# Deeper gather ring staged in the late rows of the split adjacency, plus an unrolled attention loop with folded leaky-ReLU and bias

A Trainium2 kernel in raw Bass, reviewed for correctness before it was run.

## The reference

~~~python
import numpy as np
import jax
import jax.numpy as jnp
def _softmax(x, axis=-1):
    return jax.nn.softmax(x, axis=axis)
def _gelu(x):
    return jax.nn.gelu(x, approximate=True)
def _silu(x):
    return jax.nn.silu(x)
def _sigmoid(x):
    return jax.nn.sigmoid(x)
def _layernorm(x, axis=-1, eps=1e-05):
    m = jnp.mean(x, axis=axis, keepdims=True)
    v = jnp.var(x, axis=axis, keepdims=True)
    return (x - m) / jnp.sqrt(v + eps)
def _scatter_add(tgt, idx, src, axis=0):
    return tgt.at[idx].add(src)
def _segment_sum(src, seg, n):
    return jax.ops.segment_sum(src, seg, n)
kernel_name = 'mk_adj_resnorm_d1_adj_r2_5f6a17'
def setup_inputs(seed: int=0):
    np.random.seed(seed)
    _w = jnp.asarray
    def _rec_inputs():
        import jax
        import jax.numpy as jnp
        _gk = jax.random.key(seed)
        x = -9.806e-05 + 1 * jax.random.normal(jax.random.fold_in(_gk, 1), (2048, 128), jnp.float32)
        _a = jax.random.bernoulli(jax.random.fold_in(_gk, 2), 0.00195312, (2048, 2048))
        _a = jnp.logical_or(_a, jnp.swapaxes(_a, -1, -2))
        _a = jnp.logical_or(_a, jnp.eye(2048, dtype=bool))
        _af = _a.astype(jnp.float32)
        _af = _af * jax.random.uniform(jax.random.fold_in(_gk, 3), (2048, 2048), jnp.float32, 0.05, 1)
        adj = _af
        return (x, adj)
    x, adj = _rec_inputs()
    def _L0_gnn_setup():
        import jax, jax.numpy as jnp
        import numpy as np
        N_NODE = 2048
        N_FEA_IN = 128
        N_FEA_OUT = 128
        key = jax.random.key(seed)
        k_x, k_a, k_w, k_att = jax.random.split(key, 4)
        stdv_w = 1.0 / np.sqrt(N_FEA_OUT)
        stdv_a = 1.0 / np.sqrt(2 * N_FEA_OUT)
        X = jax.random.normal(k_x, (N_NODE, N_FEA_IN), dtype=jnp.float32)
        A = jax.random.uniform(k_a, (N_NODE, N_NODE), dtype=jnp.float32)
        W = jax.random.uniform(k_w, (N_FEA_IN, N_FEA_OUT), minval=-stdv_w, maxval=stdv_w, dtype=jnp.float32)
        a = jax.random.uniform(k_att, (1, 2 * N_FEA_OUT), minval=-stdv_a, maxval=stdv_a, dtype=jnp.float32)
        return {'X': X, 'A': A, 'W': W, 'a': a}
    _L0_gnn_all = _L0_gnn_setup()
    _L0_gnn_in = {k: v for k, v in _L0_gnn_all.items() if k in ('W', 'a')}
    del _L0_gnn_all
    return {'x': x, 'adj': adj, 'L0_gnn_W': _L0_gnn_in['W'], 'L0_gnn_a': _L0_gnn_in['a']}
def reference(x, adj, L0_gnn_W, L0_gnn_a):
    import jax
    import jax.numpy as jnp
    def _L0_gnn_ref(X, A, W, a):
        import jax, jax.numpy as jnp
        import numpy as np
        N_NODE = 2048
        N_FEA_IN = 128
        N_FEA_OUT = 128
        XW = jnp.matmul(X, W)
        f = W.shape[1]
        s_col = jnp.matmul(XW, a[0, :f])
        s_row = jnp.matmul(XW, a[0, f:])
        Z1 = jax.nn.leaky_relu(s_row[:, None] + s_col[None, :], negative_slope=0.01)
        den = jnp.exp(Z1)
        num = jnp.matmul(A, den)
        att = jnp.where(num != 0, den / jnp.where(num != 0, num, 1.0), 0.0)
        H = jnp.matmul(A, jnp.matmul(att, XW))
        return H
    x = _layernorm(x + _L0_gnn_ref(x, adj, L0_gnn_W, L0_gnn_a), axis=-1)
    return x
_drawn_inputs = setup_inputs
def setup_inputs(seed=0):
    import zlib
    import numpy as np
    out = dict(_drawn_inputs(seed))
    spreads = {}
    factors = {}
    for name, (base, spread) in spreads.items():
        noise = np.random.default_rng([zlib.crc32(name.encode()), seed]).standard_normal(out[name].shape)
        drawn = base * np.exp(spread * noise) if base else spread * noise
        out[name] = jnp.asarray(drawn.astype(out[name].dtype))
    for name, factor in factors.items():
        out[name] = (out[name] * factor).astype(out[name].dtype)
    return out
~~~

## The kernel before

This version passed the check below.

Parts that the change does not touch are left out, as marked.

~~~python
import concourse.bass as bass
from concourse import mybir
from contextlib import ExitStack
import numpy as np
P = 128
W = 512
FEAT = 128
SLOPE = 0.01
EPS = 1e-5
TINY = 1e-18
NODES = 2048
NB = NODES // P
NS = 2 * NB - 1
BATCH = tuple((s, min(s + NB // 2, NS)) for s in range(0, NS, NB // 2))
CROW = 4
STAIR = 8
XWG = 6
LOS = 4
R = 96
DSCALE = 8 * float(np.log(2.0))
def constants():
    q = np.arange(P)
    b = (q % 32) // NB
    cols = [np.where(b == 0, 1.0, SLOPE), np.where(b == 0, q % NB, -(q % NB)), 1.0 - b, -1.0 * b]
    rows = np.concatenate([np.arange(NB) + NB - 1.0, np.arange(NS) * 1.0, np.arange(NB) * P, np.arange(NB) * P + P - 1.0])
    cst = np.concatenate([np.stack(cols, 1), np.broadcast_to(rows, (P, rows.size))], 1).astype(np.float32)
    before = (q[:, None] < q[None, :]).astype(np.float32)
    ids = np.stack(np.broadcast_arrays(np.arange(NB)[None, :], q[:, None]), 2).astype(np.float32)
    return cst, before, ids
def graph_attention_layernorm(nc, xT, x, adjT, w, wT, a2, cst, before, ids, out):
    F32 = mybir.dt.float32
    F16 = mybir.dt.float16
    BF16 = mybir.dt.bfloat16
    I32 = mybir.dt.int32
    U32 = mybir.dt.uint32
    ALU = mybir.AluOpType
    ACT = mybir.ActivationFunctionType
    AX = mybir.AxisListType
    N = NODES
    NC = N // W
    NP2 = NB // 2
    H = N // 2
    NG = 3
    ctx = ExitStack()
    with ctx:
        def sb(name, shape, dt=F32):
            return ctx.enter_context(nc.sbuf_tensor(name, shape, dt))
        def sem(name):
            return ctx.enter_context(nc.semaphore(name))
        def dram(name, shape, dt=F32):
            return nc.dram_tensor(name, shape, dt, kind="Internal").ap()
# ... lines 52 to 56 left out
        D = sb("D", [P, 2, NS, P], F16)
# ... lines 58 to 61 left out
        E = sb("E", [P, 2, NB, R], F16)
        rcol = sb("rcol", [P, NB])
        ccol = sb("ccol", [P, NB])
        rs = sb("rs", [P, NB])
        cs = sb("cs", [P, NB])
        rank = sb("rank", [P, 2, NB])
        ranku = sb("ranku", [P, NB], U32)
        rest = sb("rest", [P, NB])
        perm = sb("perm", [P, 2, 3, NB], U32)
        onesb = sb("onesb", [P, 1], BF16)
        rslot = sb("rslot", [P, NS])
        cstt = sb("cstt", [P, 4 + NB + NS + 2 * NB])
        ident = sb("ident", [P, P])
        a2s = sb("a2s", [P, 2])
        xwp = sb("xwp", [P, 2, FEAT])
        split = sb("split", [P, 2, NB], U32)
        incl = sb("incl", [P, NB * NB])
        place = sb("place", [P, 2, NB])
        grp = sb("grp", [P, NB])
        sc = sb("sc", [P, 8])
        t16 = sb("t16", [P, 4, NB])
        eexp = sb("eexp", [P, 2, NB])
        steps = sb("steps", [P, 2, NS])
        lohi = sb("lohi", [P, 2, NB], I32)
        jk = sb("jk", [P, NS], I32)
        mask = sb("mask", [P, NB])
        epst = sb("epst", [P, 2])
        stats = sb("stats", [P, NB, 6])
        mv = sb("mv", [P, NB, 2])
        rstd = sb("rstd", [P, NB])
        cj = sb("cj", [P, 2])
        z16 = sb("z16", [P, P], F16)
        xTs = tmp
        wTs = stage[:, N:N + FEAT]
        ws = stage[:, N + FEAT:N + 2 * FEAT]
        wa = stage[:, N + 2 * FEAT:N + 4 * FEAT].rearrange("p (i q) -> p i q", i=2)
        vals = xws[:, 0:5 * NB].bitcast(BF16).rearrange("p (i b v) -> p i b v", i=2, v=5)
        sorted5 = xws[:, 128:128 + 10 * NB].rearrange("p (i v b) -> p i v b", i=2, v=5)
        tie = xws[:, 384:384 + 3 * P // 2].bitcast(BF16).rearrange("p (i q) -> p i q", i=3)
        tri = xws[:, 640:640 + P]
        idt = xws[:, 768:768 + 2 * NB].rearrange("p (b v) -> p b v", v=2)
        less = xws[:, 800:864].bitcast(BF16)
        ones16 = xws[:, 864:928].bitcast(BF16)
        cmp3 = xws[:, 1024:1024 + NB * NB].rearrange("p (j b) -> p j b", j=NB)
        spread = xws[:, 1536:1536 + NB * NB]
        onesr = xws[:, 1792:1792 + P]
        flags = [D[:, :, :, :].rearrange("p a s j -> p (a s j)")[:, i * N:(i + 1) * N].bitcast(BF16) for i in range(3)]
        lowhot = flags[0].rearrange("p (b j) -> p b j", b=NB)
        hot = flags[2][:, 0:NB * NB]
        hot3 = hot.rearrange("p (m j) -> p m j", m=NB)
        highhot = flags[2][:, NB * NB:2 * NB * NB].rearrange("p (b h) -> p b h", b=NB)
        moved = flags[1][:, 0:NB * 5 * NB].rearrange("p (b v h) -> p b v h", b=NB, v=5)
        ramp16 = wgt
        st = [stage[:, g * H:(g + 1) * H] for g in range(NG)]
        q_t = [crow[:, 0:W], crow[:, W:2 * W]]
        lz_t = [crow[:, 2 * W:3 * W], crow[:, 3 * W:4 * W]]
        L_t = [tmp[:, i * W:(i + 1) * W] for i in range(NC)]
        att = [stage[:, (2 + i) * W:(3 + i) * W] for i in range(4)]
        BT = rrow
        Bn = crow
        Bs = xws
        B16 = D[:, :, 0:NB, :]
        HT = rrow
        xs = stage[:, 0:N]
        y = crow[:, :].rearrange("p (b f) -> p b f", b=NB)
        d_xw = dram("d_xw", [N, FEAT])
        d_b = dram("d_b", [N, FEAT])
        ps = ctx.enter_context(nc.psum_tensor("ps", [P, 8, W], F32))
        num = [ps[:, c, :] for c in range(NC)]
        bt = [ps[:, NC + c, :] for c in range(NC)]
        names = """in_w in_x in_c p_wa wa_sb p_row p_col r_even r_odd row_c rcol_sb ccol_sb p_xw xw_sb xw_out
            const ramp flags flags_used ranked_sb hots p_place perm_r perm_c thr hot p_pre cmax crow_t crow_sb
            slots_ready mask_ready g0 g1 g2 hi_done lo_dve lo_pool e_zero e_ready p_sums sums_hi sums_sb
            m_ready e_exp v d_z d_lz d_exp d_lo w_exp w_m w_hi w_lo xws_in cj_ready num_ready q_ready
            lz_ready sq_done ln_done sub_done exp_done att_ready bt_added xwp_ready bt_sb b_t b_sb b_out
            b_in0 b_in1 bhi_done blo_done ht ht_sb h_t x_in var std y_ready stored""".split()
        S = {n: sem(n) for n in names}
        block = ctx.enter_context(nc.Block())
        def wait_lo(engine, n):
            engine.wait_ge(S["lo_dve"], n + 1 - (n + 1) // LOS)
            if n + 1 >= LOS:
                engine.wait_ge(S["lo_pool"], (n + 1) // LOS)
        def batch(i):
            s0, s1 = BATCH[i]
            o = (i % 2) * (N // 2)
            return (tmp[:, o:o + (s1 - s0) * P], [D[:, d, s0:s1, :].rearrange("p s j -> p (s j)") for d in range(2)], s1)
        @block.sync
        def _(sp):
            sp.dma_start(wTs[:, :], wT).then_inc(S["in_w"], 16)
# ... lines 151 to 157 left out
            sp.dma_start(d_xw.rearrange("(b p) f -> p b f", p=P), stage[:, 0:N].rearrange("p (b f) -> p b f", b=NB)
                         ).then_inc(S["xw_out"], 16)
            sp.wait_ge(S["bt_added"], NB * NC)
            sp.dma_start(xs.rearrange("p (b f) -> p b f", b=NB), x.rearrange("(b p) f -> p b f", p=P)).then_inc(S["x_in"], 16)
            sp.wait_ge(S["b_out"], 16 * NB)
            for g in range(2):
                sp.dma_start(Bs[:, g * N // 2:(g + 1) * N // 2].rearrange("p (b f) -> p b f", b=NB // 2),
# ... lines 165 to 171 left out
        def _(pool):
            nc.gpsimd.memset(ident[:, :], 1.0).then_inc(S["const"], 1)
            nc.gpsimd.memset(epst[:, 0:1], EPS).then_inc(S["const"], 1)
            nc.gpsimd.memset(epst[:, 1:2], TINY).then_inc(S["const"], 1)
            nc.gpsimd.memset(E[:, :, :, :], 0.0).then_inc(S["e_zero"], 1)
            pool.wait_ge(S["const"], 3)
            nc.gpsimd.affine_select(out=ident[:, :], in_=ident[:, :], compare_op=ALU.is_equal, fill=0.0, base=0,
                                    pattern=[[-1, P]], channel_multiplier=1).then_inc(S["const"], 1)
            nc.gpsimd.iota(ramp16[:, :], pattern=[[1, N]], base=0, channel_multiplier=0,
                           allow_small_or_imprecise_dtypes=True).then_inc(S["ramp"], 1)
            nc.gpsimd.memset(onesb[:, :], 1.0).then_inc(S["const"], 1)
            pool.wait_ge(S["perm_r"], 1)
            pool.wait_ge(S["xw_out"], 16)
            rows = adjT.rearrange("k (h i) -> (k h) i", h=2)
            def fetch(n):
                b, h = divmod(n, 2)
                if n >= NG:
                    wait_lo(pool, n - NG)
                nc.gpsimd.indirect_dma_start(
                    out=st[n % NG], out_offset=None, in_=rows,
                    in_offset=bass.IndirectOffsetOnAxis(ap=perm[:, 0, h, b:b + 1], axis=0)).then_inc(S[f"g{n % NG}"], 16)
            for n in range(NG):
                fetch(n)
            for n in range(2 * NB):
                b, h = divmod(n, 2)
                if n % LOS == LOS - 1:
                    pool.wait_ge(S["hi_done"], n + 1)
                    nc.gpsimd.tensor_tensor(Alo[:, b, h * H:(h + 1) * H], st[n % NG], Ahi[:, b, h * H:(h + 1) * H],
                                            ALU.subtract).then_inc(S["lo_pool"], 1)
                if n + NG < 2 * NB:
                    fetch(n + NG)
                if n == STAIR + 1:
                    pool.wait_ge(S["mask_ready"], 1)
                    pool.wait_ge(S["w_exp"], 1)
                    w3 = tmp[0:R, :].rearrange("p (b j) -> p b j", b=NB)
                    nc.gpsimd.tensor_tensor(w3, w3, mask[0:R, :].unsqueeze(2).to_broadcast([R, NB, P]), ALU.mult
                                            ).then_inc(S["w_m"], 1)
                if n == XWG:
                    pool.wait_ge(S["perm_c"], 1)
                if XWG <= n < XWG + NB:
                    for b in range(n - XWG, n - XWG + 1):
                        nc.gpsimd.indirect_dma_start(
                            out=xws[:, b * FEAT:(b + 1) * FEAT], out_offset=None, in_=d_xw,
                            in_offset=bass.IndirectOffsetOnAxis(ap=perm[:, 1, 2, b:b + 1], axis=0)).then_inc(S["xws_in"], 16)
            pool.wait_ge(S["d_z"], NS)
            def pair(J0, first):
                for u in range(2):
                    for c in range(NC):
                        t = (J0 + u) * NC + c
                        if c == 0:
                            if not first:
                                pool.wait_ge(S["q_ready"], t - NC)
                            nc.gpsimd.tensor_copy(cj[:, u:u + 1], cs[:, bass.ds(J0 + u, 1)]).then_inc(S["cj_ready"], 1)
                            pool.wait_ge(S["cj_ready"], J0 + u + 1)
                        if not (first and u == 0 and c < 2):
                            pool.wait_ge(S["lz_ready"], t - 1)
                        nc.gpsimd.tensor_tensor(q_t[c % 2], rrow[:, c * W:(c + 1) * W],
                                                cj[:, u:u + 1].to_broadcast([P, W]), ALU.add).then_inc(S["q_ready"], 1)
            pair(0, True)
            with pool.Fori(1, NP2) as p:
                pair(2 * p, False)
            for b in range(NB):
                if b % 4 == 0:
                    pool.wait_ge(S["b_sb"], b // 4 + 1)
                nc.gpsimd.indirect_dma_start(
                    out=d_b, out_offset=bass.IndirectOffsetOnAxis(ap=ranku[:, b:b + 1], axis=0),
                    in_=Bn[:, b * FEAT:(b + 1) * FEAT], in_offset=None).then_inc(S["b_out"], 16)
        def transpose_back(pe, c):
            pe.wait_ge(S["ht_sb"], c + 1)
# ... lines 241 to 244 left out
        def _(pe):
            pe.wait_ge(S["in_w"], 32)
            nc.tensor.matmul(bt[0][:, 0:2], wTs[:, :], a2s[:, :], start=True, stop=True).then_inc(S["p_wa"], 1)
            pe.wait_ge(S["in_x"], 32)
            pe.wait_ge(S["wa_sb"], 1)
            pe.wait_ge(S["const"], 4)
            for i in (1, 0):
# ... lines 252 to 254 left out
                for c in range(NC):
                    nc.tensor.matmul(num[c], wa[:, i, :], xTs[:, c * W:(c + 1) * W], start=True, stop=True).then_inc(S["p_row"], 1)
                if i == 0:
                    pe.wait_ge(S["row_c"], 1)
                for b in range(NB):
                    if i and b % 4 == 0:
                        h, c = divmod(b // 4, 2)
                        pe.wait_ge(S["r_odd"] if c else S["r_even"], h + 1)
                    mm = nc.tensor.transpose(bt[2 + i][:, 32 * b:32 * b + 32], (rrow if i else crow)[0:32, b * P:(b + 1) * P],
                                             ident[0:32, 0:32])
# ... lines 265 to 270 left out
            for b in range(NB):
# ... lines 272 to 276 left out
                nc.tensor.matmul(bt[0][:, b:b + 1], tie[:, b % 3, :], onesb[:, :], start=False, stop=(b == NB - 1),
                                 skip_group_check=True).then_inc(S["flags_used"], 1)
            def place_sorted(i):
                pe.wait_ge(S["hots"], i + 1)
# ... lines 281 to 285 left out
            pe.wait_ge(S["perm_r"], 1)
            nc.tensor.matmul(bt[0][:, 0:NB], onesr[0:1, :], rs[0:1, :], start=True, stop=True).then_inc(S["thr"], 1)
            pe.wait_ge(S["hot"], 1)
            nc.tensor.matmul(bt[2][:, 0:NB * NB], less[:, :], hot[:, :], start=True, stop=True)
            nc.tensor.matmul(bt[3][:, 0:NB * NB], ones16[:, :], hot[:, :], start=True, stop=True).then_inc(S["p_pre"], 1)
            pe.wait_ge(S["xw_sb"], 1)
            for n in range(2 * NB):
# ... lines 293 to 300 left out
                if n == 0:
                    pe.wait_ge(S["e_ready"], 2)
                b, h = divmod(n, 2)
                wait_lo(pe, n)
                for c in (2 * h, 2 * h + 1):
                    for i, (e, a) in enumerate(((0, Ahi), (0, Alo), (1, Ahi))):
                        mm = nc.tensor.matmul(ps[0:R, c, :], E[:, e, b, :], a[:, b, c * W:(c + 1) * W],
                                              start=(b == 0 and i == 0), stop=(b == NB - 1 and i == 2))
                if b == NB - 1:
                    mm.then_inc(S["p_sums"], 1)
            def add_bt(J, u, c, first, last):
                t = J * NC + c
                if c == 0:
                    pe.wait_ge(S["xwp_ready"], J + 1)
                pe.wait_ge(S["att_ready"], t + 1)
                nc.tensor.matmul(bt[c], xwp[:, u, :], att[c], start=first, stop=last).then_inc(S["bt_added"], 1)
            pe.wait_ge(S["w_lo"], 1)
            pe.wait_ge(S["d_lo"], len(BATCH))
            LAG = 3
            def ends_of(J):
                return (pe.value_load(lohi[0:1, 0, bass.ds(J, 1)], min_val=0, max_val=NB - 1),
                        pe.value_load(lohi[0:1, 1, bass.ds(J, 1)], min_val=1, max_val=NB))
            def pair(J0, first, last):
                for u in range(2):
                    J = J0 + u
                    if u == 0:
                        lo, hi1 = ends_of(J)
                    else:
                        lo, hi1 = lo_next, hi1_next
                    for c in range(NC):
                        if u == 0 and c == NC - 1:
                            lo_next, hi1_next = ends_of(J + 1)
                        t = J * NC + c
                        if first and u == 0:
                            pe.wait_ge(S["sums_sb"], c + 1)
                        else:
                            pe.wait_ge(S["att_ready"], t - NC + 1)
                        nc.tensor.matmul(num[c], wgt[0:R, bass.ds(J * P, P)], sums[0:R, c * W:(c + 1) * W],
                                         start=True, stop=False, skip_group_check=True)
                        with pe.Fori(lo, hi1) as k:
                            slot = J + (NB - 1) - k
                            for i, (d, a) in enumerate(((0, Ahi), (0, Alo), (1, Ahi))):
                                nc.tensor.matmul(num[c], D[:, d, bass.ds(slot, 1), :], a[:, bass.ds(k, 1), c * W:(c + 1) * W],
                                                 start=False, stop=(i == 2), skip_group_check=True)
                        nc.tensor.matmul(num[c][:, 0:1], z16[:, :], z16[:, 0:1], start=False, stop=True,
                                         skip_group_check=True).then_inc(S["num_ready"], 1)
                        if not (first and u == 0 and c < LAG):
                            pu, pc = divmod(u * NC + c - LAG, NC)
                            add_bt(J0 + pu, pu % 2, pc, first and pu == 0, last and pu == 1)
            pair(0, True, False)
            with pe.Fori(1, NP2 - 1) as p:
                pair(2 * p, False, False)
            pair(NB - 2, False, True)
            def transpose_b(c):
                pe.wait_ge(S["bt_sb"], c + 1)
                for b in range(4 * c, 4 * c + 4):
                    mm = nc.tensor.transpose(num[c][:, (b % 4) * P:(b % 4 + 1) * P], BT[:, b * P:(b + 1) * P], ident[:, :])
                mm.then_inc(S["b_t"], 1)
            for c in range(NC - LAG, NC):
                add_bt(NB - 1, 1, c, False, True)
                transpose_b(c - 1)
            transpose_b(NC - 1)
            for c in range(NC):
                for k in range(NB):
                    if c == 0 and k % (NB // 2) == 0:
                        pe.wait_ge(S["blo_done"], k // (NB // 2) + 1)
                    for i, (d, a) in enumerate(((0, Ahi), (0, Alo), (1, Ahi))):
                        mm = nc.tensor.matmul(bt[c], B16[:, d, k, :], a[:, k, c * W:(c + 1) * W],
                                              start=(k == 0 and i == 0), stop=(k == NB - 1 and i == 2))
                mm.then_inc(S["ht"], 1)
                if c:
# ... lines 372 to 374 left out
        def _(act):
            nc.scalar.preload_act_table_set("natural_log_exp_and_others")
            for c in (0, 2):
                act.wait_ge(S["p_row"], c + 1)
                nc.scalar.copy(rrow[:, c * W:(c + 1) * W], num[c]).then_inc(S["r_even"], 1)
            act.wait_ge(S["p_row"], 2 * NC)
            nc.scalar.copy(crow[:, :], ps[:, 0:4, :].rearrange("p c w -> p (c w)")).then_inc(S["row_c"], 1)
            act.wait_ge(S["p_xw"], 1)
            nc.scalar.copy(stage[:, 0:N], ps[:, 0:4, :].rearrange("p c w -> p (c w)")).then_inc(S["xw_sb"], 1)
            act.wait_ge(S["m_ready"], 1)
            nc.scalar.activation(eexp[:, 0, :], rs[:, :], ACT.Exp, bias=sc[:, 0:1]).then_inc(S["e_exp"], 1)
            nc.scalar.activation(eexp[:, 1, :], rs[:, :], ACT.Exp, bias=sc[:, 1:2], scale=SLOPE).then_inc(S["e_exp"], 1)
            for n in range(2 * NB):
                b, h = divmod(n, 2)
                act.wait_ge(S[f"g{n % NG}"], 16 * (n // NG + 1))
                nc.scalar.copy(Ahi[:, b, h * H:(h + 1) * H], st[n % NG]).then_inc(S["hi_done"], 1)
                if n == CROW:
                    act.wait_ge(S["cmax"], 1)
                    act.wait_ge(S["crow_t"], 1)
                    nc.scalar.copy(crow[:, :], ps[:, 4:8, :].rearrange("p c w -> p (c w)")).then_inc(S["crow_sb"], 1)
                if n == STAIR + 1:
                    act.wait_ge(S["slots_ready"], 1)
                    nc.scalar.activation(tmp[0:R, :], crow[0:R, :], ACT.Exp, bias=sc[0:R, 6:7], scale=cstt[0:R, 0:1]
                                         ).then_inc(S["w_exp"], 1)
                    jc = nc.values_load_multi_w_load_instructions(
                        jk[0:1, :], engines=[mybir.EngineType.Activation], min_val=0, max_val=(NB - 1) * P,
                        skip_runtime_bounds_check_because="a multiple of 128 below N")[1]
                if n == STAIR + 2:
                    act.wait_ge(S["w_m"], 1)
                    nc.scalar.copy(wgt[0:R, :], tmp[0:R, :]).then_inc(S["w_hi"], 1)
                for i in range(len(BATCH)):
                    z, _, s1 = batch(i)
                    if n == STAIR + 3 + 2 * i:
                        if i == 0:
                            act.wait_ge(S["w_lo"], 1)
                        if i >= 2:
                            act.wait_ge(S["d_lo"], i - 1)
                        for s in range(BATCH[i][0], s1):
                            o = (s - BATCH[i][0]) * P
                            nc.scalar.activation(z[:, o:o + P], crow[:, bass.ds(jc[s], P)], ACT.Identity, bias=rslot[:, s:s + 1]
                                                 ).then_inc(S["d_z"], 1)
                    if n == STAIR + 4 + 2 * i:
                        act.wait_ge(S["d_lz"], i + 1)
                        nc.scalar.activation(z, z, ACT.Exp, bias=sc[:, 5:6]).then_inc(S["d_exp"], 1)
            for c in range(NC):
                act.wait_ge(S["p_sums"], c // 2 + 1)
                nc.scalar.copy(sums[0:R, c * W:(c + 1) * W], ps[0:R, c, :]).then_inc(S["sums_hi"], 1)
            act.wait_ge(S["xws_in"], 16 * NB)
            act.wait_ge(S["d_lo"], len(BATCH))
            def exp_of(t, c):
                act.wait_ge(S["sub_done"], t + 1)
                nc.scalar.activation(L_t[c], L_t[c], ACT.Exp, bias=sc[:, 4:5]).then_inc(S["exp_done"], 1)
            def pair(J0, first):
                for u in range(2):
                    J = J0 + u
                    for c in range(NC):
                        t = J * NC + c
                        if c == 0:
                            if not first:
                                act.wait_ge(S["bt_added"], (J - 1) * NC)
                            nc.scalar.copy(xwp[:, u, :], xws[:, bass.ds(J * FEAT, FEAT)]).then_inc(S["xwp_ready"], 1)
                        act.wait_ge(S["num_ready"], t + 1)
                        if not (first and u == 0):
                            act.wait_ge(S["att_ready"], t - NC + 1)
                        nc.scalar.activation(L_t[c], num[c], ACT.Square, scale=1.0 / 256).then_inc(S["sq_done"], 1)
                        act.wait_ge(S["sq_done"], t + 1)
                        nc.scalar.activation(L_t[c], L_t[c], ACT.Ln, bias=epst[:, 1:2]).then_inc(S["ln_done"], 1)
                        if not (first and u == 0 and c == 0):
                            exp_of(t - 1, (c - 1) % NC)
            pair(0, True)
            with act.Fori(1, NP2) as p:
                pair(2 * p, False)
            exp_of(NB * NC - 1, NC - 1)
            def b_out(c):
                act.wait_ge(S["b_t"], c + 1)
                nc.scalar.activation(Bn[:, c * W:(c + 1) * W], num[c], ACT.Identity).then_inc(S["b_sb"], 1)
            for c in range(NC):
                act.wait_ge(S["bt_added"], (NB - 1) * NC + c + 1)
                nc.scalar.activation(BT[:, c * W:(c + 1) * W], bt[c], ACT.Identity).then_inc(S["bt_sb"], 1)
                if c:
                    b_out(c - 1)
            b_out(NC - 1)
            for g in range(2):
                act.wait_ge(S[f"b_in{g}"], 16)
                nc.scalar.copy(B16[:, 0, g * NB // 2:(g + 1) * NB // 2, :].rearrange("p b f -> p (b f)"),
                               Bs[:, g * N // 2:(g + 1) * N // 2]).then_inc(S["bhi_done"], 1)
            for c in range(NC):
                act.wait_ge(S["ht"], c + 1)
                nc.scalar.copy(HT[:, c * W:(c + 1) * W], bt[c]).then_inc(S["ht_sb"], 1)
            for c in range(NC):
                act.wait_ge(S["var"], c + 1)
                nc.scalar.activation(rstd[:, 4 * c:4 * c + 4], mv[:, 4 * c:4 * c + 4, 1], ACT.Sqrt, bias=epst[:, 0:1]
                                     ).then_inc(S["std"], 1)
        @block.vector
        def _(dve):
# ... lines 470 to 474 left out
            V = nc.vector
            dve.wait_ge(S["p_wa"], 1)
            V.tensor_copy(wa[:, :, :], bt[0][:, 0:2].unsqueeze(2).to_broadcast([P, 2, P])).then_inc(S["wa_sb"], 1)
            for c in (1, 3):
                dve.wait_ge(S["p_row"], c + 1)
                V.tensor_copy(rrow[:, c * W:(c + 1) * W], num[c]).then_inc(S["r_odd"], 1)
            dve.wait_ge(S["in_c"], 48)
            link(V.memset(z16[:, :], 0.0))
            def values(i, col):
                link(V.tensor_copy(vals[:, i, :, 0:2], idt[:, :, :]))
                link(V.tensor_copy(vals[:, i, :, 2], col[:, :]))
                link(V.tensor_tensor(rest[:, :], col[:, :], vals[:, i, :, 2], ALU.subtract))
                link(V.tensor_copy(vals[:, i, :, 3], rest[:, :]))
                link(V.tensor_tensor(rest[:, :], rest[:, :], vals[:, i, :, 3], ALU.subtract))
                link(V.tensor_copy(vals[:, i, :, 4], rest[:, :]))
            def rank_step(b):
# ... lines 491 to 511 left out
            def fetch_places(i, out_col, done):
# ... lines 513 to 519 left out
                link(V.tensor_tensor(rest[:, :], s5[:, 3, :], s5[:, 4, :], ALU.add))
                V.tensor_tensor(out_col[:, :], rest[:, :], s5[:, 2, :], ALU.add).then_inc(S[done], 1)
                dve.wait_ge(S[done], 1)
            dve.wait_ge(S["p_col"], 1)
            V.tensor_copy(rcol[:, :], bt[3][:, 0:W:W // NB]).then_inc(S["rcol_sb"], 1)
            dve.wait_ge(S["rcol_sb"], 1)
            dve.wait_ge(S["r_even"], 2)
# ... lines 527 to 535 left out
            dve.wait_ge(S["p_col"], 2)
            V.tensor_copy(ccol[:, :], bt[2][:, 0:W:W // NB]).then_inc(S["ccol_sb"], 1)
            V.tensor_reduce(sc[:, 2:3], crow[:, :], AX.X, ALU.max).then_inc(S["cmax"], 1)
            dve.wait_ge(S["flags_used"], NB)
            link(V.tensor_copy(ranku[:, :], bt[0][:, 0:NB]))
# ... lines 541 to 546 left out
            link(V.tensor_scalar(sc[:, 0:1], sc[:, 7:8], -1.0, None, ALU.mult))
            V.tensor_scalar(sc[:, 1:2], sc[:, 7:8], -SLOPE, None, ALU.mult).then_inc(S["m_ready"], 1)
            link(V.tensor_tensor(cmp3, ccol[:, :].unsqueeze(2).to_broadcast([P, NB, NB]),
                                 bt[0][:, 0:NB].unsqueeze(1).to_broadcast([P, NB, NB]), ALU.add))
# ... lines 551 to 553 left out
            V.tensor_tensor(hot3, grp[:, :].unsqueeze(1).to_broadcast([P, NB, NB]),
                            ramp16[:, 0:NB].unsqueeze(2).to_broadcast([P, NB, NB]), ALU.is_equal).then_inc(S["hot"], 1)
            dve.wait_ge(S["p_pre"], 1)
            link(V.tensor_tensor_scan(incl[:, :], onesr[:, 0:1].to_broadcast([P, NB * NB]), bt[3][:, 0:NB * NB], 0.0, ALU.mult, ALU.add))
# ... lines 558 to 561 left out
            mark_places(1, split[:, 0, :])
            dve.wait_ge(S["e_exp"], 2)
            dve.wait_ge(S["e_zero"], 1)
            Ef = [E[:, d, :, :].rearrange("p b r -> p (b r)") for d in range(2)]
            for d in range(2):
                for g in range(3):
                    for br in range(2):
# ... lines 569 to 572 left out
                        else:
                            i = V.tensor_tensor(dst, eexp[:, br, :], Ef[0][:, o:o + (R + 1) * (NB - 1) + 1:R + 1], ALU.subtract)
                i.then_inc(S["e_ready"], 1)
                dve.wait_ge(S["e_ready"], d + 1)
            def staircase():
                rmax = sc[:, 7:8]
# ... lines 579 to 595 left out
                link(V.scalar_tensor_tensor(t16[:, 2, :], hi, cstt[:, 3:4], t16[:, 2, :], ALU.mult, ALU.add))
                V.tensor_scalar(mask[:, :], t16[:, 2, :], cstt[:, 1:2], None, ALU.is_gt).then_inc(S["mask_ready"], 1)
                dve.wait_ge(S["mask_ready"], 1)
            def staircase_slots():
                lo = t16[:, 0, :]
# ... lines 601 to 613 left out
                link(V.tensor_tensor(s3, s3, rs[:, :].unsqueeze(1).to_broadcast([P, NS, NB]), ALU.mult))
                V.tensor_reduce(rslot[:, :], s3, AX.X, ALU.add).then_inc(S["slots_ready"], 1)
            def leaky_relu(i):
                z, _, s1 = batch(i)
                dve.wait_ge(S["d_z"], s1)
                V.scalar_tensor_tensor(z, z, SLOPE, z, ALU.mult, ALU.max).then_inc(S["d_lz"], 1)
            def den_halves(i):
                z, (hi16, lo16), _ = batch(i)
                dve.wait_ge(S["d_exp"], i + 1)
                link(V.tensor_copy(hi16, z))
                V.tensor_tensor(lo16, z, hi16, ALU.subtract).then_inc(S["d_lo"], 1)
            for n in range(2 * NB):
                if n == 2:
# ... lines 627 to 631 left out
                if n == STAIR + 3:
                    dve.wait_ge(S["w_hi"], 1)
                    V.tensor_tensor(wgt[64:R, :], tmp[64:R, :], wgt[64:R, :], ALU.subtract).then_inc(S["w_lo"], 1)
                for i in range(len(BATCH)):
                    if n == STAIR + 4 + 2 * i:
                        leaky_relu(i)
                    if n == STAIR + 5 + 2 * i:
                        den_halves(i)
                if n % LOS < LOS - 1:
                    b, h = divmod(n, 2)
                    dve.wait_ge(S["hi_done"], n + 1)
                    V.tensor_tensor(Alo[:, b, h * H:(h + 1) * H], st[n % NG], Ahi[:, b, h * H:(h + 1) * H],
                                    ALU.subtract).then_inc(S["lo_dve"], 1)
            for c in range(NC):
                dve.wait_ge(S["sums_hi"], c + 1)
                V.tensor_tensor(sums[32:64, c * W:(c + 1) * W], ps[32:64, c, :], sums[32:64, c * W:(c + 1) * W],
                                ALU.subtract).then_inc(S["sums_sb"], 1)
            def att_of(t, c, first):
                dve.wait_ge(S["exp_done"], t + 1)
                if not first:
                    dve.wait_ge(S["bt_added"], t - NC + 1)
                V.scalar_tensor_tensor(att[c], num[c], 1.0 / 256, L_t[c], ALU.mult, ALU.mult).then_inc(S["att_ready"], 1)
            def pair(J0, first):
                for u in range(2):
                    J = J0 + u
                    for c in range(NC):
                        t = J * NC + c
                        dve.wait_ge(S["q_ready"], t + 1)
                        if not (first and u == 0 and c < 2):
                            dve.wait_ge(S["sub_done"], t - 1)
                        V.scalar_tensor_tensor(lz_t[c % 2], q_t[c % 2], SLOPE, q_t[c % 2], ALU.mult, ALU.max).then_inc(S["lz_ready"], 1)
                        dve.wait_ge(S["lz_ready"], t + 1)
                        dve.wait_ge(S["ln_done"], t + 1)
                        V.tensor_tensor(L_t[c], lz_t[c % 2], L_t[c], ALU.subtract).then_inc(S["sub_done"], 1)
                        if not (first and u == 0 and c == 0):
                            att_of(t - 1, (c - 1) % NC, first and (u == 0 or c == 0))
            pair(0, True)
            with dve.Fori(1, NP2) as p:
                pair(2 * p, False)
            att_of(NB * NC - 1, NC - 1, False)
            for g in range(2):
                dve.wait_ge(S["bhi_done"], g + 1)
                gb = slice(g * NB // 2, (g + 1) * NB // 2)
                V.tensor_tensor(B16[:, 1, gb, :].rearrange("p b f -> p (b f)"), Bs[:, g * N // 2:(g + 1) * N // 2],
                                B16[:, 0, gb, :].rearrange("p b f -> p (b f)"), ALU.subtract).then_inc(S["blo_done"], 1)
            dve.wait_ge(S["x_in"], 16)
            dve.wait_ge(S["b_out"], 16 * NB)
            for c in range(NC):
                dve.wait_ge(S["h_t"], c + 1)
# ... lines 681 to 694 left out
def kernel(x, adj, L0_gnn_W, L0_gnn_a):
# ... lines 696 to 711 left out
    args = [nc.dram_tensor(n, v.shape, mybir.dt.from_np(v.dtype), kind="ExternalInput").ap() for n, v in arrays.items()]
    args.append(nc.dram_tensor("out", x.shape, mybir.dt.float32, kind="ExternalOutput").ap())
# ... lines 714 to 717 left out
~~~

## The change

The change widens the adjacency gather ring from three stage slots to eleven by borrowing the not-yet-filled rows 12 to 15 of `Ahi` and `Alo` as fp32 landing space, and gives GpSimd every third low-half subtraction. The attention loop is unrolled: leaky-ReLU becomes one VectorE instruction, `max(SLOPE*row + shift, row)`, with the column score restored through the Exp bias. GpSimd's add, the per-block `xwp` copy and the dummy zero matmul disappear. The rank-R product is split into two half-bank matmuls, one opening the PSUM group and one closing it and signalling `num_ready`.

~~~diff
--- before.py
+++ after.py
@@ -13,10 +13,11 @@
 NS = 2 * NB - 1
 BATCH = tuple((s, min(s + NB // 2, NS)) for s in range(0, NS, NB // 2))
 CROW = 4
 STAIR = 8
-XWG = 6
-LOS = 4
+XWG = 21
+LOS = 3
+LATE = 12
 R = 96
 DSCALE = 8 * float(np.log(2.0))
 def constants():
     q = np.arange(P)
@@ -37,9 +38,8 @@
     ACT = mybir.ActivationFunctionType
     AX = mybir.AxisListType
     N = NODES
     NC = N // W
-    NP2 = NB // 2
     H = N // 2
     NG = 3
     ctx = ExitStack()
     with ctx:
@@ -72,9 +72,10 @@
         rslot = sb("rslot", [P, NS])
         cstt = sb("cstt", [P, 4 + NB + NS + 2 * NB])
         ident = sb("ident", [P, P])
         a2s = sb("a2s", [P, 2])
-        xwp = sb("xwp", [P, 2, FEAT])
+        shift = sb("shift", [P, NB])
+        ebias = sb("ebias", [P, NB])
         split = sb("split", [P, 2, NB], U32)
         incl = sb("incl", [P, NB * NB])
         place = sb("place", [P, 2, NB])
         grp = sb("grp", [P, NB])
@@ -88,10 +89,8 @@
         epst = sb("epst", [P, 2])
         stats = sb("stats", [P, NB, 6])
         mv = sb("mv", [P, NB, 2])
         rstd = sb("rstd", [P, NB])
-        cj = sb("cj", [P, 2])
-        z16 = sb("z16", [P, P], F16)
         xTs = tmp
         wTs = stage[:, N:N + FEAT]
         ws = stage[:, N + FEAT:N + 2 * FEAT]
         wa = stage[:, N + 2 * FEAT:N + 4 * FEAT].rearrange("p (i q) -> p i q", i=2)
@@ -111,11 +110,13 @@
         hot3 = hot.rearrange("p (m j) -> p m j", m=NB)
         highhot = flags[2][:, NB * NB:2 * NB * NB].rearrange("p (b h) -> p b h", b=NB)
         moved = flags[1][:, 0:NB * 5 * NB].rearrange("p (b v h) -> p b v h", b=NB, v=5)
         ramp16 = wgt
-        st = [stage[:, g * H:(g + 1) * H] for g in range(NG)]
-        q_t = [crow[:, 0:W], crow[:, W:2 * W]]
-        lz_t = [crow[:, 2 * W:3 * W], crow[:, 3 * W:4 * W]]
+        late = [a[:, b, :].bitcast(F32) for b in range(LATE, NB) for a in (Alo, Ahi)]
+        ring = late[1:] + [stage[:, g * H:(g + 1) * H] for g in range(NG)] + late[:1]
+        RG = len(ring)
+        lz_t = [crow[:, i * W:(i + 1) * W] for i in range(2)]
+        r01 = [stage[:, 0:H], crow[:, H:N]]
         L_t = [tmp[:, i * W:(i + 1) * W] for i in range(NC)]
         att = [stage[:, (2 + i) * W:(3 + i) * W] for i in range(4)]
         BT = rrow
         Bn = crow
@@ -130,18 +131,22 @@
         num = [ps[:, c, :] for c in range(NC)]
         bt = [ps[:, NC + c, :] for c in range(NC)]
         names = """in_w in_x in_c p_wa wa_sb p_row p_col r_even r_odd row_c rcol_sb ccol_sb p_xw xw_sb xw_out
             const ramp flags flags_used ranked_sb hots p_place perm_r perm_c thr hot p_pre cmax crow_t crow_sb
-            slots_ready mask_ready g0 g1 g2 hi_done lo_dve lo_pool e_zero e_ready p_sums sums_hi sums_sb
-            m_ready e_exp v d_z d_lz d_exp d_lo w_exp w_m w_hi w_lo xws_in cj_ready num_ready q_ready
-            lz_ready sq_done ln_done sub_done exp_done att_ready bt_added xwp_ready bt_sb b_t b_sb b_out
+            slots_ready mask_ready hi_done lo_dve lo_pool e_zero e_ready p_sums sums_hi sums_sb
+            m_ready e_exp v d_z d_lz d_exp d_lo w_exp w_m w_hi w_lo xws_in r01_sb shift_sb num_ready
+            lz_ready sq_done ln_done sub_done exp_done att_ready bt_added bt_sb b_t b_sb b_out
             b_in0 b_in1 bhi_done blo_done ht ht_sb h_t x_in var std y_ready stored""".split()
+        names += [f"g{i}" for i in range(RG)]
         S = {n: sem(n) for n in names}
         block = ctx.enter_context(nc.Block())
         def wait_lo(engine, n):
             engine.wait_ge(S["lo_dve"], n + 1 - (n + 1) // LOS)
             if n + 1 >= LOS:
                 engine.wait_ge(S["lo_pool"], (n + 1) // LOS)
+        def wait_vacated(engine, n, part):
+            if n // 2 >= LATE:
+                wait_lo(engine, n // 2 * 2 - (2 if part is Ahi else 3))
         def batch(i):
             s0, s1 = BATCH[i]
             o = (i % 2) * (N // 2)
             return (tmp[:, o:o + (s1 - s0) * P], [D[:, d, s0:s1, :].rearrange("p s j -> p (s j)") for d in range(2)], s1)
@@ -180,57 +185,42 @@
             nc.gpsimd.iota(ramp16[:, :], pattern=[[1, N]], base=0, channel_multiplier=0,
                            allow_small_or_imprecise_dtypes=True).then_inc(S["ramp"], 1)
             nc.gpsimd.memset(onesb[:, :], 1.0).then_inc(S["const"], 1)
             pool.wait_ge(S["perm_r"], 1)
-            pool.wait_ge(S["xw_out"], 16)
             rows = adjT.rearrange("k (h i) -> (k h) i", h=2)
             def fetch(n):
                 b, h = divmod(n, 2)
-                if n >= NG:
-                    wait_lo(pool, n - NG)
+                if n == RG - NG - 1:
+                    pool.wait_ge(S["xw_out"], 16)
+                if n >= RG:
+                    wait_lo(pool, n - RG)
                 nc.gpsimd.indirect_dma_start(
-                    out=st[n % NG], out_offset=None, in_=rows,
-                    in_offset=bass.IndirectOffsetOnAxis(ap=perm[:, 0, h, b:b + 1], axis=0)).then_inc(S[f"g{n % NG}"], 16)
-            for n in range(NG):
+                    out=ring[n % RG], out_offset=None, in_=rows,
+                    in_offset=bass.IndirectOffsetOnAxis(ap=perm[:, 0, h, b:b + 1], axis=0)).then_inc(S[f"g{n % RG}"], 16)
+            for n in range(RG):
                 fetch(n)
             for n in range(2 * NB):
                 b, h = divmod(n, 2)
                 if n % LOS == LOS - 1:
                     pool.wait_ge(S["hi_done"], n + 1)
-                    nc.gpsimd.tensor_tensor(Alo[:, b, h * H:(h + 1) * H], st[n % NG], Ahi[:, b, h * H:(h + 1) * H],
+                    wait_vacated(pool, n, Alo)
+                    nc.gpsimd.tensor_tensor(Alo[:, b, h * H:(h + 1) * H], ring[n % RG], Ahi[:, b, h * H:(h + 1) * H],
                                             ALU.subtract).then_inc(S["lo_pool"], 1)
-                if n + NG < 2 * NB:
-                    fetch(n + NG)
+                if n + RG < 2 * NB:
+                    fetch(n + RG)
                 if n == STAIR + 1:
                     pool.wait_ge(S["mask_ready"], 1)
                     pool.wait_ge(S["w_exp"], 1)
                     w3 = tmp[0:R, :].rearrange("p (b j) -> p b j", b=NB)
                     nc.gpsimd.tensor_tensor(w3, w3, mask[0:R, :].unsqueeze(2).to_broadcast([R, NB, P]), ALU.mult
                                             ).then_inc(S["w_m"], 1)
                 if n == XWG:
                     pool.wait_ge(S["perm_c"], 1)
-                if XWG <= n < XWG + NB:
-                    for b in range(n - XWG, n - XWG + 1):
+                if XWG <= n < XWG + NB // 2:
+                    for b in range(2 * (n - XWG), 2 * (n - XWG + 1)):
                         nc.gpsimd.indirect_dma_start(
                             out=xws[:, b * FEAT:(b + 1) * FEAT], out_offset=None, in_=d_xw,
                             in_offset=bass.IndirectOffsetOnAxis(ap=perm[:, 1, 2, b:b + 1], axis=0)).then_inc(S["xws_in"], 16)
-            pool.wait_ge(S["d_z"], NS)
-            def pair(J0, first):
-                for u in range(2):
-                    for c in range(NC):
-                        t = (J0 + u) * NC + c
-                        if c == 0:
-                            if not first:
-                                pool.wait_ge(S["q_ready"], t - NC)
-                            nc.gpsimd.tensor_copy(cj[:, u:u + 1], cs[:, bass.ds(J0 + u, 1)]).then_inc(S["cj_ready"], 1)
-                            pool.wait_ge(S["cj_ready"], J0 + u + 1)
-                        if not (first and u == 0 and c < 2):
-                            pool.wait_ge(S["lz_ready"], t - 1)
-                        nc.gpsimd.tensor_tensor(q_t[c % 2], rrow[:, c * W:(c + 1) * W],
-                                                cj[:, u:u + 1].to_broadcast([P, W]), ALU.add).then_inc(S["q_ready"], 1)
-            pair(0, True)
-            with pool.Fori(1, NP2) as p:
-                pair(2 * p, False)
             for b in range(NB):
                 if b % 4 == 0:
                     pool.wait_ge(S["b_sb"], b // 4 + 1)
                 nc.gpsimd.indirect_dma_start(
@@ -307,58 +297,49 @@
                         mm = nc.tensor.matmul(ps[0:R, c, :], E[:, e, b, :], a[:, b, c * W:(c + 1) * W],
                                               start=(b == 0 and i == 0), stop=(b == NB - 1 and i == 2))
                 if b == NB - 1:
                     mm.then_inc(S["p_sums"], 1)
-            def add_bt(J, u, c, first, last):
-                t = J * NC + c
+            def add_bt(t):
+                J, c = divmod(t, NC)
                 if c == 0:
-                    pe.wait_ge(S["xwp_ready"], J + 1)
+                    pe.wait_ge(S["xws_in"], 16 * NB)
                 pe.wait_ge(S["att_ready"], t + 1)
-                nc.tensor.matmul(bt[c], xwp[:, u, :], att[c], start=first, stop=last).then_inc(S["bt_added"], 1)
+                nc.tensor.matmul(bt[c], xws[:, J * FEAT:(J + 1) * FEAT], att[c], start=(J == 0), stop=(J == NB - 1)
+                                 ).then_inc(S["bt_added"], 1)
             pe.wait_ge(S["w_lo"], 1)
             pe.wait_ge(S["d_lo"], len(BATCH))
             LAG = 3
+            HW = W // 2
             def ends_of(J):
-                return (pe.value_load(lohi[0:1, 0, bass.ds(J, 1)], min_val=0, max_val=NB - 1),
-                        pe.value_load(lohi[0:1, 1, bass.ds(J, 1)], min_val=1, max_val=NB))
-            def pair(J0, first, last):
-                for u in range(2):
-                    J = J0 + u
-                    if u == 0:
-                        lo, hi1 = ends_of(J)
+                return (pe.value_load(lohi[0:1, 0, J:J + 1], min_val=0, max_val=NB - 1),
+                        pe.value_load(lohi[0:1, 1, J:J + 1], min_val=1, max_val=NB))
+            for J in range(NB):
+                lo, hi1 = ends_of(J)
+                for c in range(NC):
+                    t = J * NC + c
+                    if J == 0:
+                        pe.wait_ge(S["sums_sb"], c + 1)
                     else:
-                        lo, hi1 = lo_next, hi1_next
-                    for c in range(NC):
-                        if u == 0 and c == NC - 1:
-                            lo_next, hi1_next = ends_of(J + 1)
-                        t = J * NC + c
-                        if first and u == 0:
-                            pe.wait_ge(S["sums_sb"], c + 1)
-                        else:
-                            pe.wait_ge(S["att_ready"], t - NC + 1)
-                        nc.tensor.matmul(num[c], wgt[0:R, bass.ds(J * P, P)], sums[0:R, c * W:(c + 1) * W],
-                                         start=True, stop=False, skip_group_check=True)
-                        with pe.Fori(lo, hi1) as k:
-                            slot = J + (NB - 1) - k
-                            for i, (d, a) in enumerate(((0, Ahi), (0, Alo), (1, Ahi))):
-                                nc.tensor.matmul(num[c], D[:, d, bass.ds(slot, 1), :], a[:, bass.ds(k, 1), c * W:(c + 1) * W],
-                                                 start=False, stop=(i == 2), skip_group_check=True)
-                        nc.tensor.matmul(num[c][:, 0:1], z16[:, :], z16[:, 0:1], start=False, stop=True,
-                                         skip_group_check=True).then_inc(S["num_ready"], 1)
-                        if not (first and u == 0 and c < LAG):
-                            pu, pc = divmod(u * NC + c - LAG, NC)
-                            add_bt(J0 + pu, pu % 2, pc, first and pu == 0, last and pu == 1)
-            pair(0, True, False)
-            with pe.Fori(1, NP2 - 1) as p:
-                pair(2 * p, False, False)
-            pair(NB - 2, False, True)
+                        pe.wait_ge(S["att_ready"], t - NC + 1)
+                    o = c * W
+                    nc.tensor.matmul(num[c][:, 0:HW], wgt[0:R, J * P:(J + 1) * P], sums[0:R, o:o + HW],
+                                     start=True, stop=False, skip_group_check=True)
+                    with pe.Fori(lo, hi1) as k:
+                        slot = J + (NB - 1) - k
+                        for d, a in ((0, Ahi), (0, Alo), (1, Ahi)):
+                            nc.tensor.matmul(num[c], D[:, d, bass.ds(slot, 1), :], a[:, bass.ds(k, 1), o:o + W],
+                                             start=False, stop=False, skip_group_check=True)
+                    nc.tensor.matmul(num[c][:, HW:W], wgt[0:R, J * P:(J + 1) * P], sums[0:R, o + HW:o + W],
+                                     start=False, stop=True, skip_group_check=True).then_inc(S["num_ready"], 1)
+                    if t >= LAG:
+                        add_bt(t - LAG)
             def transpose_b(c):
                 pe.wait_ge(S["bt_sb"], c + 1)
                 for b in range(4 * c, 4 * c + 4):
                     mm = nc.tensor.transpose(num[c][:, (b % 4) * P:(b % 4 + 1) * P], BT[:, b * P:(b + 1) * P], ident[:, :])
                 mm.then_inc(S["b_t"], 1)
             for c in range(NC - LAG, NC):
-                add_bt(NB - 1, 1, c, False, True)
+                add_bt((NB - 1) * NC + c)
                 transpose_b(c - 1)
             transpose_b(NC - 1)
             for c in range(NC):
                 for k in range(NB):
@@ -385,10 +366,11 @@
             nc.scalar.activation(eexp[:, 0, :], rs[:, :], ACT.Exp, bias=sc[:, 0:1]).then_inc(S["e_exp"], 1)
             nc.scalar.activation(eexp[:, 1, :], rs[:, :], ACT.Exp, bias=sc[:, 1:2], scale=SLOPE).then_inc(S["e_exp"], 1)
             for n in range(2 * NB):
                 b, h = divmod(n, 2)
-                act.wait_ge(S[f"g{n % NG}"], 16 * (n // NG + 1))
-                nc.scalar.copy(Ahi[:, b, h * H:(h + 1) * H], st[n % NG]).then_inc(S["hi_done"], 1)
+                act.wait_ge(S[f"g{n % RG}"], 16 * (n // RG + 1))
+                wait_vacated(act, n, Ahi)
+                nc.scalar.copy(Ahi[:, b, h * H:(h + 1) * H], ring[n % RG]).then_inc(S["hi_done"], 1)
                 if n == CROW:
                     act.wait_ge(S["cmax"], 1)
                     act.wait_ge(S["crow_t"], 1)
                     nc.scalar.copy(crow[:, :], ps[:, 4:8, :].rearrange("p c w -> p (c w)")).then_inc(S["crow_sb"], 1)
@@ -418,34 +400,29 @@
                         nc.scalar.activation(z, z, ACT.Exp, bias=sc[:, 5:6]).then_inc(S["d_exp"], 1)
             for c in range(NC):
                 act.wait_ge(S["p_sums"], c // 2 + 1)
                 nc.scalar.copy(sums[0:R, c * W:(c + 1) * W], ps[0:R, c, :]).then_inc(S["sums_hi"], 1)
-            act.wait_ge(S["xws_in"], 16 * NB)
+            wait_lo(act, 2 * NB - 1)
+            act.wait_ge(S["d_z"], NS)
+            for h in range(2):
+                nc.scalar.mul(r01[h], rrow[:, h * H:(h + 1) * H], SLOPE).then_inc(S["r01_sb"], 1)
             act.wait_ge(S["d_lo"], len(BATCH))
-            def exp_of(t, c):
+            act.wait_ge(S["shift_sb"], 2)
+            def exp_of(t):
+                J, c = divmod(t, NC)
                 act.wait_ge(S["sub_done"], t + 1)
-                nc.scalar.activation(L_t[c], L_t[c], ACT.Exp, bias=sc[:, 4:5]).then_inc(S["exp_done"], 1)
-            def pair(J0, first):
-                for u in range(2):
-                    J = J0 + u
-                    for c in range(NC):
-                        t = J * NC + c
-                        if c == 0:
-                            if not first:
-                                act.wait_ge(S["bt_added"], (J - 1) * NC)
-                            nc.scalar.copy(xwp[:, u, :], xws[:, bass.ds(J * FEAT, FEAT)]).then_inc(S["xwp_ready"], 1)
-                        act.wait_ge(S["num_ready"], t + 1)
-                        if not (first and u == 0):
-                            act.wait_ge(S["att_ready"], t - NC + 1)
-                        nc.scalar.activation(L_t[c], num[c], ACT.Square, scale=1.0 / 256).then_inc(S["sq_done"], 1)
-                        act.wait_ge(S["sq_done"], t + 1)
-                        nc.scalar.activation(L_t[c], L_t[c], ACT.Ln, bias=epst[:, 1:2]).then_inc(S["ln_done"], 1)
-                        if not (first and u == 0 and c == 0):
-                            exp_of(t - 1, (c - 1) % NC)
-            pair(0, True)
-            with act.Fori(1, NP2) as p:
-                pair(2 * p, False)
-            exp_of(NB * NC - 1, NC - 1)
+                nc.scalar.activation(L_t[c], L_t[c], ACT.Exp, bias=ebias[:, J:J + 1]).then_inc(S["exp_done"], 1)
+            for t in range(NB * NC):
+                c = t % NC
+                act.wait_ge(S["num_ready"], t + 1)
+                if t >= NC:
+                    act.wait_ge(S["att_ready"], t - NC + 1)
+                nc.scalar.activation(L_t[c], num[c], ACT.Square, scale=1.0 / 256).then_inc(S["sq_done"], 1)
+                act.wait_ge(S["sq_done"], t + 1)
+                nc.scalar.activation(L_t[c], L_t[c], ACT.Ln, bias=epst[:, 1:2]).then_inc(S["ln_done"], 1)
+                if t:
+                    exp_of(t - 1)
+            exp_of(NB * NC - 1)
             def b_out(c):
                 act.wait_ge(S["b_t"], c + 1)
                 nc.scalar.activation(Bn[:, c * W:(c + 1) * W], num[c], ACT.Identity).then_inc(S["b_sb"], 1)
             for c in range(NC):
@@ -478,9 +455,8 @@
             for c in (1, 3):
                 dve.wait_ge(S["p_row"], c + 1)
                 V.tensor_copy(rrow[:, c * W:(c + 1) * W], num[c]).then_inc(S["r_odd"], 1)
             dve.wait_ge(S["in_c"], 48)
-            link(V.memset(z16[:, :], 0.0))
             def values(i, col):
                 link(V.tensor_copy(vals[:, i, :, 0:2], idt[:, :, :]))
                 link(V.tensor_copy(vals[:, i, :, 2], col[:, :]))
                 link(V.tensor_tensor(rest[:, :], col[:, :], vals[:, i, :, 2], ALU.subtract))
@@ -639,37 +615,44 @@
                         den_halves(i)
                 if n % LOS < LOS - 1:
                     b, h = divmod(n, 2)
                     dve.wait_ge(S["hi_done"], n + 1)
-                    V.tensor_tensor(Alo[:, b, h * H:(h + 1) * H], st[n % NG], Ahi[:, b, h * H:(h + 1) * H],
+                    wait_vacated(dve, n, Alo)
+                    V.tensor_tensor(Alo[:, b, h * H:(h + 1) * H], ring[n % RG], Ahi[:, b, h * H:(h + 1) * H],
                                     ALU.subtract).then_inc(S["lo_dve"], 1)
             for c in range(NC):
                 dve.wait_ge(S["sums_hi"], c + 1)
                 V.tensor_tensor(sums[32:64, c * W:(c + 1) * W], ps[32:64, c, :], sums[32:64, c * W:(c + 1) * W],
                                 ALU.subtract).then_inc(S["sums_sb"], 1)
-            def att_of(t, c, first):
+            V.tensor_scalar(shift[:, :], cs[:, :], SLOPE - 1.0, None, ALU.mult).then_inc(S["shift_sb"], 1)
+            V.tensor_scalar(ebias[:, :], cs[:, :], sc[:, 4:5], None, ALU.add).then_inc(S["shift_sb"], 1)
+            dve.wait_ge(S["shift_sb"], 2)
+            dve.wait_ge(S["d_z"], NS)
+            def lz_of(t):
+                J, c = divmod(t, NC)
+                if t < NC:
+                    dve.wait_ge(S["r01_sb"], c // 2 + 1)
+                if t >= 2:
+                    dve.wait_ge(S["sub_done"], t - 1)
+                V.scalar_tensor_tensor(lz_t[t % 2], r01[c // 2][:, c % 2 * W:(c % 2 + 1) * W], shift[:, J:J + 1], rrow[:, c * W:(c + 1) * W],
+                                       ALU.add, ALU.max).then_inc(S["lz_ready"], 1)
+            def att_of(t):
+                c = t % NC
                 dve.wait_ge(S["exp_done"], t + 1)
-                if not first:
+                if t >= NC:
                     dve.wait_ge(S["bt_added"], t - NC + 1)
                 V.scalar_tensor_tensor(att[c], num[c], 1.0 / 256, L_t[c], ALU.mult, ALU.mult).then_inc(S["att_ready"], 1)
-            def pair(J0, first):
-                for u in range(2):
-                    J = J0 + u
-                    for c in range(NC):
-                        t = J * NC + c
-                        dve.wait_ge(S["q_ready"], t + 1)
-                        if not (first and u == 0 and c < 2):
-                            dve.wait_ge(S["sub_done"], t - 1)
-                        V.scalar_tensor_tensor(lz_t[c % 2], q_t[c % 2], SLOPE, q_t[c % 2], ALU.mult, ALU.max).then_inc(S["lz_ready"], 1)
-                        dve.wait_ge(S["lz_ready"], t + 1)
-                        dve.wait_ge(S["ln_done"], t + 1)
-                        V.tensor_tensor(L_t[c], lz_t[c % 2], L_t[c], ALU.subtract).then_inc(S["sub_done"], 1)
-                        if not (first and u == 0 and c == 0):
-                            att_of(t - 1, (c - 1) % NC, first and (u == 0 or c == 0))
-            pair(0, True)
-            with dve.Fori(1, NP2) as p:
-                pair(2 * p, False)
-            att_of(NB * NC - 1, NC - 1, False)
+            lz_of(0)
+            for t in range(NB * NC):
+                c = t % NC
+                if t + 1 < NB * NC:
+                    lz_of(t + 1)
+                dve.wait_ge(S["lz_ready"], t + 1)
+                dve.wait_ge(S["ln_done"], t + 1)
+                V.tensor_tensor(L_t[c], lz_t[t % 2], L_t[c], ALU.subtract).then_inc(S["sub_done"], 1)
+                if t:
+                    att_of(t - 1)
+            att_of(NB * NC - 1)
             for g in range(2):
                 dve.wait_ge(S["bhi_done"], g + 1)
                 gb = slice(g * NB // 2, (g + 1) * NB // 2)
                 V.tensor_tensor(B16[:, 1, gb, :].rearrange("p b f -> p (b f)"), Bs[:, g * N // 2:(g + 1) * N // 2],
~~~

## The check

The check is the build for the chip, then a run in the instruction-level simulator with its race detector on. The run must end, and the outputs must be finite and agree with the reference within bounds. The ways it can end:

A. it passes
B. a data race: two accesses to the same memory (SBUF, PSUM or DRAM) that nothing orders, a PSUM bank conflict among them
C. a semaphore race: a wait that different increments can meet, or an increment or clear that is not ordered with a wait and can change what the wait sees
D. deadlock or hang: instructions wait on each other for ever, whether the build finds the cycle, the simulator stops, or the run times out
E. NaN or inf turns up in an output or on the way
F. wrong values: finite, but they differ from the reference by more than the check allows
G. a read of memory that was never written or still holds another tile's data, or an access out of bounds
H. the build refuses the kernel: no space, an operand or instruction that the hardware rules do not allow, or a check of the builder such as low-precision accumulation
I. the chip stops the program with an error

## The review, before the run

**Ring slots (highest risk).** `RG` is 7+3+1 = 11. The slots are Ahi12, Alo13, Ahi13, Alo14, Ahi14, Alo15, Ahi15, three stage slots, Alo12.
- The last fetches into borrowed rows are n = 22 (Ahi12), 21 (Alo12), 24 (Ahi13), 23 (Alo13), 26 (Ahi14), 25 (Alo14), 28 (Ahi15) and 27 (Alo15).
- `wait_lo(engine, n // 2 * 2 - (2 if part is Ahi else 3))` gives 22/21 for n = 24, 25, then 24/23, 26/25 and 28/27. Every pair matches.
- `lo` of n implies `hi_done` of n, which implies ScalarE saw `g`. The DMA write, ScalarE read and subtract read therefore all precede the overwrite.
- No step copies a row onto itself: n=24 reads Ahi13 into row 12, n=26 reads Ahi14 into row 13, n=28 reads Ahi15 into row 14.
- Refetch waits on `wait_lo(pool, n - RG)`, with one semaphore per slot, so one gather is in flight per semaphore.
- `fetch(7)` is the first to touch `stage` and carries the `xw_out` wait. The `d_xw` gathers come later on the same queue.

**Counts with LOS=3.** GpSimd does n = 2, 5, …, 29 (10) and VectorE does 22. `wait_lo(act, 31)` asks for 22 and 10. Self-waits, such as VectorE at n=24 asking `lo_dve >= 15`, ask only for earlier work. ScalarE at n=28 needs GpSimd's n=26, which needs only `hi_done` 27 and lo 23. There is no cycle.

**xws.** All 16 gathers run at n = 21..28, after `perm_c` and after lo 20. PE waits for the full `16 * NB`. The reload as `Bs` follows `bt_added` and `b_out`.

**r01 and lz_t.** `r01[0]` is `stage[:, 0:1024]`; `att` begins at 1024. `r01[1]` is `crow[:, 1024:2048]`; `lz_t` occupies 0..1023. ScalarE writes `r01` after `wait_lo(act, 31)` and `d_z` 31, so slot 7's last reader (n=29) and the `crow` readers are finished. VectorE waits for `d_z` before writing `lz_t`.

**Tail reuse.** `BT` chunk c overwrites `rrow` after `bt_added` 61+c, hence after att 60+c and its lz. `b_out(0)` follows att 61, issued after sub 62, the last reader of `lz_t[0]`. `b_out(1)` follows att 62, after sub 63. `b_out(2)` follows att 63. Loading `xs` waits for all 64 `bt_added`.

**Loop progress.** PE at t needs att t-4, then att t-3 for `add_bt`. Att t-3 needs from PE num t-2 and, through `bt_added` t-6, add t-7, both already issued. VectorE's `lz_of(t+1)` needs sub t-1, already issued. The tail adds 61..63, completing 64.

**Arithmetic.** max(0.01r − 0.99c, r) + c equals max(0.01(r+c), r+c). `ebias` restores c per partition, and both small tensors are covered by `shift_sb` 2.

**PSUM group (least trust).** `start=True` now writes only columns 0:256; full-width matmuls follow, then 256:512 with `start=False`. The Trainium skill's PSUM page states that a first matmul clears written-bits for the whole 2 KiB bank on the quadrants it writes. The right half therefore overwrites once and then accumulates, even with zero loop trips. A narrower clear would add old sums from J=0 on. The left half's last matmul has no stop, but `skip_group_check=True` is set. The rank columns of `bt[0]` are already read after matmuls with `skip_group_check=True`. Each bank's next start waits for `att_ready` t-3, or `sums_sb` for J=0.

**Build.** Widening 16-bit to fp32 by `bitcast` has aligned offsets and strides. Sixteen `value_load` pairs on PE raise register demand if values are never released; ScalarE already takes 31 loaded values. Freed SBUF exceeds the two new [P, 16] tensors. Scratch aliases in omitted lines cannot be checked here.

Chances: A 78, B 5, C 2, D 3, E 1, F 4, G 1, H 5, I 1.

Forecast: A

## The result

The version passed the check. It also gave the right result on a Trainium2 chip.

## Why

The version passed the check and gave the right result on a chip. No run with a part left out is shown, so what follows is read from the code, and every slip named is not run.

**Borrowed adjacency rows.** The ring order is Ahi12, Alo13, Ahi13, Alo14, Ahi14, Alo15, Ahi15, three stage slots, Alo12.
- With `RG` = 11, the last loads into row 12 are n = 22 (Ahi12) and n = 21 (Alo12). Row 13 gets 24 and 23, row 14 gets 26 and 25, and row 15 gets 28 and 27.
- `wait_lo(engine, n // 2 * 2 - (2 if part is Ahi else 3))` asks for exactly those numbers when row 12, 13, 14 or 15 is filled.
- A finished low half n follows `hi_done` n and the gather of n, so nothing still uses the slot.

The placement of `late[:1]` at the end matters. With plain `late` first and the formula unchanged, Ahi12 would last hold n = 23. ScalarE would then wait only for 22, while GpSimd, which owns n = 23, could still be reading.

**Slot refill.** `wait_lo(pool, n - RG)` precedes each refill, and each slot has its own semaphore `g{n % RG}`. The ScalarE wait `16 * (n // RG + 1)` can therefore be met only by that slot's own gathers. Sharing one semaphore among slots would have let a later gather's early increments fill the count.

**Opening and closing a PSUM bank.** The `start=True` matmul writes 256 columns only, on all 128 partitions. The Trainium skill's PSUM page says such a matmul clears the written-bits of the whole 2 KiB bank on the quadrants it writes. The right half then overwrites on its first write and adds afterwards. A clear of the written columns alone would have added old bank contents to the right half: the `ps[0:R, c, :]` sums already at J = 0, and the previous block's product from J = 1 on. The right result therefore fits the whole-bank clear. The closing right-half matmul carries `num_ready`, and TensorE finishes matmuls in order, so the signal covers the loop before it.

**Reuse of `num`, `L_t` and `att`.** PE starts t after `att_ready` t-3, that is after att t-4, the last reader of that bank. ScalarE's Square uses the same wait before it overwrites `L_t[c]`. `att_of` waits for `bt_added` t-3 before it overwrites `att[c]`.

**Progress.** `add_bt(t - LAG)` needs att t-3. VectorE issues that in trip t-2, which needs from PE num t-2 and, through `bt_added` t-6, add t-7; PE has issued both by then. The loop issues adds 0 to 60 and the tail 61 to 63, which makes the 64 that the SP queue waits for.

**Scratch in `crow`, `stage` and `rrow`.** ScalarE writes `r01` after `wait_lo(act, 2 * NB - 1)` and `d_z` 31. VectorE waits for `r01_sb` `c // 2 + 1`; with a constant 1, `lz_of(2)` would be tied to the write of `r01[1]` by ScalarE's program order alone, through `ln_done` 1 and `sub_done` 1. At the end, `exp_of(NB * NC - 1)` makes ScalarE wait for `sub_done` 64. Every read of `lz_t`, `r01` and `rrow` by the loop is then over before ScalarE writes `BT` or `Bn`.

**Numbers.** max(0.01r − 0.99c, r) + c equals the leaky ReLU of r + c, with `shift` holding −0.99c and `ebias` restoring c. The factor `SLOPE` alone in `shift` would have given wrong attention weights.

**Not settled.** The evidence does not show whether any banded loop has zero trips, how close PE's value loads come to a register limit, or how the omitted lines alias scratch. Nor does it show which waits are redundant: `wait_lo(act, 2 * NB - 1)` also seems implied by `p_sums`.

## On a chip

A simulator pass leaves open whether the silicon clears a whole bank's written-bits from a half-bank first matmul; the Trainium skill's PSUM page records that clear as measured, and the right result on the chip agrees. One right chip run does not show every timing of the eleven gathers in flight; for those, the safety rests on the waits in the code.

## The review in hindsight

The forecast was right, and two steps decided it. The first listed the last load into each borrowed row and set it against `wait_vacated`: "Every pair matches." The second was the bank-wide clear: "The right half therefore overwrites once and then accumulates, even with zero loop trips."

One argument was weaker than the code allows. For the tail the review wrote "`b_out(0)` follows att 61, issued after sub 62", which leans on VectorE's issue order. The direct closure is `exp_of(NB * NC - 1)`: ScalarE itself waits for `sub_done` 64 before any `BT` or `Bn` write. That one wait covers `lz_t`, `r01` and `rrow` together. The conclusion was unaffected.

Under Build the review named register demand from the unrolled value loads as a doubt; the build accepted them.

## What to carry to other kernels

When not-yet-filled destination rows serve as landing slots, list for each slot the last index that lands there and compare it with the index the overwriting engine waits for; a rotation of the ring order shifts every one of them. When a PSUM group opens with a matmul narrower than the bank, check that its clear reaches the rest of the bank on every quadrant used, and that the signal sits on the last matmul. For buffers reused after a loop, look first for a wait on the overwriting engine itself that covers the final trip.
